# A change to a kernel

A Trainium2 kernel in raw Bass. Each change is traced through the code before it is run; then its result is given, and at the end why.

## The inputs

From the reference program:

~~~python
kernel_name = 'mk_macaron_d2_jaxref_r8_d0eea1'
~~~

The reference program's inputs, by name, type and shape:

~~~text
L0_attn_hidden_states: float32 [16, 512, 128]
L0_attn_Wq: float32 [128, 128]
L0_attn_bq: float32 [128]
L0_attn_Wk: float32 [128, 128]
L0_attn_bk: float32 [128]
L0_attn_Wv: float32 [128, 128]
L0_attn_bv: float32 [128]
L0_attn_Wo: float32 [128, 128]
L0_attn_bo: float32 [128]
L0_attn_ln_w: float32 [128]
L0_attn_ln_b: float32 [128]
L0_ffn_W: float32 [128, 128]
L0_ffn_b: float32 [128]
L0_ffn_V_r: float32 [128, 32]
L0_ffn_C: float32 [128, 32]
L1_attn_Wq: float32 [128, 128]
L1_attn_bq: float32 [128]
L1_attn_Wk: float32 [128, 128]
L1_attn_bk: float32 [128]
L1_attn_Wv: float32 [128, 128]
L1_attn_bv: float32 [128]
L1_attn_Wo: float32 [128, 128]
L1_attn_bo: float32 [128]
L1_attn_src_blocks: int32 [3]
L1_attn_tgt_blocks: int32 [3]
L1_ffn_gate_w: float32 [8, 128]
L1_ffn_w1: float32 [8, 128, 128]
L1_ffn_w2: float32 [8, 128, 128]
L1_ffn_w3: float32 [8, 128, 128]
L1_ffn_w1s: float32 [1, 128, 128]
L1_ffn_w2s: float32 [1, 128, 128]
L1_ffn_w3s: float32 [1, 128, 128]
~~~

## The kernel

This version passes the check below. Parts that the changes do not touch are left out, as marked.

~~~python
from contextlib import ExitStack
import numpy as np
import concourse.bass as bass
from concourse import mybir
F32 = mybir.dt.float32
F32R = mybir.dt.float32r
I32 = mybir.dt.int32
U32 = mybir.dt.uint32
ALU = mybir.AluOpType
ACT = mybir.ActivationFunctionType
AX_X = mybir.AxisListType.X
P = 128
NB = 16
S = 512
TC = S // P
NH = 16
HD = P // NH
NG = 4
ROWS = 32
NE = 8
EX = NE + 1
HALF = S // 2
MASK_BLOCK = 64
NJ = S // MASK_BLOCK
TOKENS_OF_BLOCK = MASK_BLOCK // NH
EPS = 1e-5
RSQRT_GUESS = float(0x5F3759DF)
ADD0 = 3 * HD
VW = HD + 1
NX = 5
QUADS = 3
B_ST, ST_RING = 0, 3
B_SM = 3
B_UT = 4
B_MOE = 5
B_SIDE = 6
WIN = 8
TURN = 12 * WIN
UNITS_SM = 16
JOB = 11
S1_AT = (0, 8, 24, 40)
S2_AT = (48, 64, 80, 88)
S2_MAX_AT = (29, 40, 62, 73)
L1_AT = (16, 32, 56, 72)
L1_MAX_AT = (-4, 7, 18, 51)
SIDE_EVENTS = frozenset("ffn_xt ffn_y p0_xt p0_qkv p0_op turn state rows o_t o_y m_xt m_logits m_gt "
                        "p1_xt p1_qkv p1_op".split())
class Timeline:
    def __init__(self):
        self.marks = []
    def at(self, pos, name, *args):
        self.marks.append((pos, len(self.marks), name, args))
    def close(self):
        self.events, self.no, self.use, count, uses = [], {}, {}, {}, 0
        for _, _, name, args in sorted(self.marks, key=lambda m: m[:2]):
            n = count[name] = count.get(name, -1) + 1
            self.no[(name,) + args] = n
            if name in SIDE_EVENTS:
                self.use[(name,) + args] = uses
                uses += 1
            self.events.append((name, args, n))
        return self
def window(t, start, kind, b, g):
    for i in range(WIN):
        t.at(start + i, "st", kind, b, g, i)
    for kc in range(TC):
        t.at(start + 2 * kc + 3.3, "pv", kind, b, g, kc)
    t.at(start + 10, "uts", kind, b, g)
    t.at(start + 11.3, "turn", kind, b, g)
    if kind == "S1":
        t.at(start + 13.3, "state", b, g)
def max_job(t, start, kind, b, g):
    for u in range(UNITS_SM):
        t.at(start + u * JOB / UNITS_SM + 0.2, "sm", kind, b, g, u)
    t.at(start + JOB + 0.5, "mx", kind, b, g)
    t.at(start + JOB + 1.3, "rows", kind, b, g)
def ffn_events(t, start, b, k):
    t.at(start, "ffn_stats", b, k)
    t.at(start + 1.4, "ffn_xt", b, k)
    t.at(start + 2.4, "ffn_bias", b, k)
    t.at(start + 4.4, "ffn_y", b, k)
def moe_events(t, start, units, b, k):
    t.at(start, "m_stats", b, k)
    t.at(start + 1.4, "m_xt", b, k)
    t.at(start + 4.4, "m_logits", b, k)
    t.at(start + 6.4, "m_probs", b, k)
    t.at(start + 7.4, "m_index", b, k)
    t.at(start + 9.4, "m_gt", b, k)
    for e in range(EX):
        t.at(units + 4 * e - 3, "m_xe", b, k, e)
        for h in range(2):
            t.at(units + 4 * e + 2 * h + 0.5, "m_gu", b, k, e, h)
    for tc in range(TC):
        t.at(units + 4 * EX + 0.5 + tc, "m_down", b, k, tc)
    t.at(units + 4 * EX + 4.5, "m_add", b, k)
def timeline():
    t = Timeline()
    for b in range(NB):
        t0 = b * TURN
        t.at(t0 - 60, "load", b)
        ffn_events(t, t0 - 37, b, 0)
        p = t0 - 32
        t.at(p, "p0_stats", b)
        t.at(p + 1.4, "p0_xt", b)
        t.at(p + 4, "p0_res", b)
        for tc in range(TC):
            t.at(p + 5.4 + tc, "p0_qkv", b, tc)
        t.at(p + 9.6, "p0_squares", b)
        t.at(p + 12, "p0_sums", b)
        for i in range(2):
            t.at(p + 17 + i, "p0_hi", b, i)
        for g, at in enumerate((-12, -10, -5, 2)):
            for i in range(2):
                t.at(t0 + at + i + 0.4, "p0_op", b, g, i)
        for g in range(NG):
            window(t, t0 + S1_AT[g], "S1", b, g)
            window(t, t0 + S2_AT[g], "S2", b, g)
            max_job(t, t0 + S2_MAX_AT[g], "S2", b, g)
            window(t, t0 + 2 * TURN + L1_AT[g], "L1", b, g)
            max_job(t, t0 + 2 * TURN + L1_MAX_AT[g], "L1", b, g)
        o = t0 + TURN + 5
        t.at(o + 0.4, "o_t", b, 0)
        t.at(o + 1.9, "o_y", b, 0)
        ffn_events(t, o + 3, b, 1)
        moe_events(t, o + 8, t0 + TURN + 27, b, 0)
        p = t0 + TURN + 69
        t.at(p, "p1_stats", b)
        t.at(p + 1.4, "p1_xt", b)
        t.at(p + 2, "p1_res", b)
        for tc in range(TC):
            t.at(p + 4.4 + tc, "p1_qkv", b, tc)
        t.at(p + 8, "p1_values", b)
        for i in range(2):
            t.at(p + 8 + i, "p1_hi", b, i)
        for n in range(TC):
            for i in range(2):
                t.at(p + 13.4 + 2 * n + i, "p1_op", b, n, i)
        o = t0 + 2 * TURN + 85
        t.at(o + 0.4, "o_t", b, 1)
        t.at(o + 1.9, "o_y", b, 1)
        if b < NB - 2:
            moe_events(t, t0 + 3 * TURN + 54, t0 + 3 * TURN + 68, b, 1)
            t.at(t0 + 3 * TURN + 111, "store", b)
        else:
            units = o + (17 if b == NB - 1 else 27)
            moe_events(t, o + 3, units, b, 1)
            t.at(units + 43, "store", b)
    return t.close()
def signals(nc, ctx, names):
    return {n: ctx.enter_context(nc.semaphore(n)) for n in names.split()}
def build(nc, x, ffn_wT, ffn_vT, ffn_cT, ffn_b, wqkv0, bqkv0, wo0, bo0, lnw, lnb,
          wqkv1, bqkv1, wo1, bo1, src, tgt, gateT, w13, w2, ident, consts, out):
    line = timeline()
    events, no, use = line.events, line.no, line.use
    with ExitStack() as ctx:
        def sb(name, shape, dt=F32):
            return ctx.enter_context(nc.sbuf_tensor(name, shape, dt))
        ps = ctx.enter_context(nc.psum_tensor("ps", [P, 8, 512], F32))
        gates_dram = [nc.dram_tensor(f"gates_dram{i}", [EX * S], F32).ap() for i in range(2)]
# ... lines 160 to 168 left out
        w13_sb = sb("w13_sb", [P, EX, 2, P])
        w2_sb = sb("w2_sb", [P, EX, P])
        maskb = sb("maskb", [P, NJ])
        X = [sb(f"X{i}", [P, TC, P]) for i in range(NX)]
# ... lines 173 to 175 left out
        O = [sb(f"O{i}", [P, TC, P]) for i in range(2)]
        OT = xT_b
# ... lines 178 to 186 left out
        uts = sb("uts", [P, S])
        mx = sb("mx", [P, TC * NG, ROWS])
# ... lines 189 to 197 left out
        G = sb("G", [P, EX * S])
        gT = sb("gT", [EX, S])
        xe = [sb(f"xe{i}", [P, S]) for i in range(2)]
        th = [sb(f"th{i}", [P, HALF]) for i in range(2)]
        hid = sb("hid", [P, EX, S])
# ... lines 203 to 211 left out
        loaded = ctx.enter_context(nc.semaphore("loaded"))
        zeroed = ctx.enter_context(nc.semaphore("zeroed"))
        prep = ctx.enter_context(nc.semaphore("prep"))
        weff_psum = ctx.enter_context(nc.semaphore("weff_psum"))
        folded = ctx.enter_context(nc.semaphore("folded"))
# ... lines 217 to 236 left out
            def _(sp):
                for dst, source in loads:
                    sp.dma_start(dst, source).then_inc(loaded, 16)
                sp.wait_ge(loaded, 16 * len(loads))
            @setup.gpsimd
            def _(pool):
                zero = [stack0[0][:], stack0[1][:], qstack[:], mx[:], v_tok[:],
                        v_sb[0][0][:], v_sb[0][1][:], v_sb[1][0][:], v_sb[1][1][:]]
                for t in zero:
                    nc.gpsimd.memset(t, 0.0).then_inc(zeroed, 1)
                pool.wait_ge(zeroed, len(zero))
                ones = [stack0[0][:, :, ADD0:ADD0 + 1], v_tok[:, :, :, HD:HD + 1]]
                ones += [v[:, 0:TC * NH * VW].rearrange("p (x e) -> p x e", e=VW)[:, :, HD:HD + 1] for v in v_sb[0]]
                for t in ones:
                    nc.gpsimd.memset(t, 1.0).then_inc(zeroed, 1)
            @setup.tensor
            def _(pe):
                pe.wait_ge(loaded, 16 * len(loads))
                nc.tensor.matmul(ps[:, 0, 0:P], vT, cT, start=True, stop=True).then_inc(weff_psum, 1)
                pe.wait_ge(prep, 5)
                nc.tensor.matmul(ps[:, 1, 0:P], cmat, weff[:], start=True, stop=True)
                nc.tensor.matmul(ps[:, 1, P:P + NE], cmat, gate_w[:], start=True, stop=True)
                nc.tensor.matmul(ps[:, 1, HALF:S], cmat, w13_flat[:, 4 * S:4 * S + HALF], start=True, stop=True)
                nc.tensor.matmul(ps[:, 2, 0:3 * P], cmat, scaled, start=True, stop=True)
                nc.tensor.matmul(ps[:, 3, 0:3 * P], lnb_sb.to_broadcast([P, P]), wqkv[0][:], start=True, stop=True)
                nc.tensor.matmul(ps[:, 0, 0:3 * P], cmat, wqkv[1][:], start=True, stop=True)
                for i in range(4):
                    ins = nc.tensor.matmul(ps[:, 4 + i, :], cmat, w13_flat[:, i * S:(i + 1) * S], start=True, stop=True)
                ins.then_inc(folded, 1)
            @setup.vector
            def _(dve):
                n = [0]
                def link(ins):
                    n[0] += 1
                    ins.then_inc(prep, 1)
                    dve.wait_ge(prep, n[0])
                scale = float(HD) ** -0.5
                dve.wait_ge(loaded, 16 * len(loads))
                link(nc.vector.tensor_scalar(cmat, id_sb[:], -1.0 / P, None, ALU.add))
                link(nc.vector.tensor_scalar(scaled, wqkv[0][:], lnw_sb, None, ALU.mult))
                link(nc.vector.tensor_scalar(wqkv[1][:, 0:P], wqkv[1][:, 0:P], scale, None, ALU.mult))
                link(nc.vector.tensor_scalar(bqkv[1][:, 0:P], bqkv[1][:, 0:P], scale, None, ALU.mult))
                dve.wait_ge(weff_psum, 1)
                link(nc.vector.tensor_tensor(weff[:], ps[:, 0, 0:P], weff[:], ALU.add))
                link(nc.vector.tensor_scalar(bffn[:], bffn[:], 0.5, None, ALU.mult))
                link(nc.vector.tensor_scalar(w2_sb[:], w2_sb[:], 0.25, None, ALU.mult))
                link(nc.vector.tensor_copy(pairs_f, pairs_i))
                own = con[:, 3 * NJ:3 * NJ + 1]
                for r in range(3):
                    link(nc.vector.tensor_scalar(hit[:, r, :], con[:, 2 * NJ:3 * NJ], pairs_f[:, 1, r:r + 1], None,
                                                 ALU.is_equal))
                    link(nc.vector.tensor_scalar(pairs_f[:, 0, r:r + 1], pairs_f[:, 0, r:r + 1], own, None,
                                                 ALU.is_equal))
                    link(nc.vector.tensor_scalar(hit[:, r, :], hit[:, r, :], pairs_f[:, 0, r:r + 1], None, ALU.mult))
                    link(nc.vector.tensor_tensor(maskb[:], con[:, 0:NJ] if r == 0 else maskb[:], hit[:, r, :],
                                                 ALU.max))
                link(nc.vector.tensor_scalar(maskb[:], maskb[:], -1.0, 1e9, ALU.add, ALU.mult))
                for tile, row in zip(stack1, (con[:, NJ:2 * NJ], maskb[:])):
                    link(nc.vector.tensor_copy(tile[:, :, ADD0:ROWS],
                                               row.unsqueeze(1).to_broadcast([P, NH * TC, NJ])))
                dve.wait_ge(folded, 1)
                link(nc.vector.tensor_scalar(weff[:], ps[:, 1, 0:P], 0.5, None, ALU.mult))
                link(nc.vector.tensor_copy(gate_w[:], ps[:, 1, P:P + NE]))
                link(nc.vector.tensor_copy(wqkv[0][:], ps[:, 2, 0:3 * P]))
                link(nc.vector.tensor_tensor(bqkv[0][:], ps[:, 3, 0:3 * P], bqkv[0][:], ALU.add))
                link(nc.vector.tensor_copy(wqkv[1][:], ps[:, 0, 0:3 * P]))
                for i in range(4):
                    link(nc.vector.tensor_copy(w13_flat[:, i * S:(i + 1) * S], ps[:, 4 + i, :]))
                link(nc.vector.tensor_copy(w13_flat[:, 4 * S:4 * S + HALF], ps[:, 1, HALF:S]))
        x_loaded = [ctx.enter_context(nc.semaphore(f"x_loaded{i}")) for i in range(2)]
        stored = [ctx.enter_context(nc.semaphore(f"stored{i}")) for i in range(2)]
        side_full = [ctx.enter_context(nc.semaphore(f"side_full{i}")) for i in range(2)]
        side_read = [ctx.enter_context(nc.semaphore(f"side_read{i}")) for i in range(2)]
        gates_in = [ctx.enter_context(nc.semaphore(f"gates_in{i}")) for i in range(3)]
        sem = signals(nc, ctx, "dve_step pool_step "
                               "st_ready exp_done pv_done ut_copied sm_ready sm_read mx_ready rows_added "
                               "state_hi state_lo o0_part o1_part o_added "
                               "ffn_var ffn_r ffn_biased ffn_done "
                               "p0_var p0_r p0_res p0_squared p0_summed p0_unit p0_hi p0_lo "
                               "p1_var p1_r p1_res p1_hi p1_lo v_moved "
                               "m_var m_r m_shifted m_exped m_indexed m_gated gates_out m_xe m_gu m_tanh m_h m_down "
                               "m_added")
        o_part = (sem["o0_part"], sem["o1_part"])
        x_dram = x.rearrange("b (c p) d -> b p c d", p=P)
        out_dram = out.rearrange("b (c p) d -> b p c d", p=P)
        def side_bank(key):
            return ps[:, B_SIDE + use[key] % 2, :]
        def filled(key):
            return side_full[use[key] % 2], use[key] // 2 + 1
        def read(key):
            return side_read[use[key] % 2], use[key] // 2 + 1
        def full_signal(key):
            return side_full[use[key] % 2]
        def read_signal(key):
            return side_read[use[key] % 2]
        def tok(b):
            return X[b % NX]
        def window_no(kind, b, g):
            return no[("uts", kind, b, g)]
        def job_no(kind, b, g):
            return no[("mx", kind, b, g)]
        def run_no(b, k):
            return no[("m_stats", b, k)]
        def layer(kind):
            return 1 if kind == "L1" else 0
        def values_of(kind, b):
            return v_sb[layer(kind)][b % 2]
# ... lines 344 to 349 left out
                return sem["ffn_done"], no[("ffn_y", b, 1)] + 1
            return sem["o_added"], no[("o_y", b, 1)] + 1
        SM_UNITS = [(j, tc) for tc in range(TC) for j in (2, 0, 3, 1)]
        def play(steps):
            for name, args, n in events:
                if name in steps:
                    steps[name](n, *args)
        block = ctx.enter_context(nc.Block())
        @block.sync
        def _(sp):
            def load(n, b):
                if b >= NX:
                    sp.wait_ge(stored[(b - NX) % 2], 16 * ((b - NX) // 2 + 1))
                sp.dma_start(tok(b)[:], x_dram[b]).then_inc(x_loaded[b % 2], 16)
            def m_gt(n, b, k):
                sp.wait_ge(*read(("m_gt", b, k)))
                sp.dma_start(gates_dram[n % 2].rearrange("(e s) -> e s", e=EX), gT[:]).then_inc(sem["gates_out"], 16)
                sp.wait_ge(sem["gates_out"], 16 * (n + 1))
                if n:
                    sp.wait_ge(sem["m_xe"], EX * n)
                for c in range(3):
                    cols = slice(c * 3 * S, (c + 1) * 3 * S)
                    sp.dma_start(G[:, cols], gates_dram[n % 2][cols].partition_broadcast(P)).then_inc(gates_in[c], 16)
            def p1_values(n, b):
                sp.wait_ge(*read(("p1_qkv", b, TC - 1)))
                v = v_sb[1][b % 2][:, 0:TC * NH * VW].rearrange("p (k g x) -> p k g x", k=TC, g=NG)
                source = v_tok[:].rearrange("p (k q) c e -> p k q (c e)", q=NG)
                for g in range(NG):
                    for q in range(NG):
                        sp.dma_start(v[ROWS * q:ROWS * (q + 1), :, g, :],
                                     source[ROWS * g:ROWS * (g + 1), :, q, :]).then_inc(sem["v_moved"], 16)
            def store(n, b):
                sp.wait_ge(sem["m_added"], run_no(b, 1) + 1)
                sp.dma_start(out_dram[b], tok(b)[:]).then_inc(stored[b % 2], 16)
            play(dict(load=load, m_gt=m_gt, p1_values=p1_values, store=store))
            for i in range(2):
                sp.wait_ge(stored[i], 16 * (NB // 2))
        @block.tensor
        def _(pe):
            def take_side(key):
                if use[key] >= 2:
                    pe.wait_ge(side_read[use[key] % 2], use[key] // 2)
                return side_bank(key)
            def turn_chunks(key, blocks):
                bank = take_side(key)
                for i, t in enumerate(blocks):
                    ins = nc.tensor.transpose(bank[:, i * P:(i + 1) * P], t, id_sb[:])
                ins.then_inc(full_signal(key), 1)
            def project(key, xT, weight, width):
                bank = take_side(key)
# ... lines 400 to 403 left out
            def token_chunks(b):
                return [tok(b)[:, tc, :] for tc in range(TC)]
            def ffn_xt(n, b, k):
                pe.wait_ge(*x_ready(b, k))
                turn_chunks(("ffn_xt", b, k), token_chunks(b))
            def ffn_y(n, b, k):
                pe.wait_ge(*read(("ffn_xt", b, k)))
                project(("ffn_y", b, k), xT_a, weff[:], P)
            def p0_xt(n, b):
                pe.wait_ge(sem["ffn_done"], no[("ffn_y", b, 0)] + 1)
                turn_chunks(("p0_xt", b), token_chunks(b))
            def p1_xt(n, b):
                pe.wait_ge(sem["m_added"], run_no(b, 0) + 1)
                turn_chunks(("p1_xt", b), token_chunks(b))
            def qkv(key, xT, a, tc):
                bank = take_side(key)
                nc.tensor.matmul(bank[:, 0:3 * P], xT[:, tc * P:(tc + 1) * P], wqkv[a][:],
                                 start=True, stop=True).then_inc(full_signal(key), 1)
            def p0_qkv(n, b, tc):
                pe.wait_ge(*read(("p0_xt", b)))
                qkv(("p0_qkv", b, tc), xT_a, 0, tc)
            def p1_qkv(n, b, tc):
                pe.wait_ge(*read(("p1_xt", b)))
                qkv(("p1_qkv", b, tc), xT_b, 1, tc)
# ... lines 428 to 431 left out
            def p1_op(n, b, c, i):
                pe.wait_ge(sem["p1_lo"], 2 * b + i + 1)
                turn_chunks(("p1_op", b, c, i), [stack1[i][:, TC * h:TC * (h + 1), :] for h in range(NG * c, NG * c + NG)])
# ... lines 435 to 464 left out
            def turn(n, kind, b, g):
                pe.wait_ge(sem["ut_copied"], n + 1)
                turn_chunks(("turn", kind, b, g), [uts[:, tc * P:(tc + 1) * P] for tc in range(TC)])
            def state(n, b, g):
                pe.wait_ge(sem["state_lo"], n + 1)
                turn_chunks(("state", b, g), [qstack[:, NG * tc:NG * (tc + 1), :] for tc in range(TC)])
# ... lines 471 to 495 left out
            def m_logits(n, b, k):
                pe.wait_ge(*read(("m_xt", b, k)))
                project(("m_logits", b, k), xT_m[n % 2], gate_w[:], NE)
            def m_gt(n, b, k):
                pe.wait_ge(sem["m_gated"], n + 1)
                bank = take_side(("m_gt", b, k))
                for tc in range(TC):
                    ins = nc.tensor.transpose(bank[0:EX, tc * P:(tc + 1) * P], gate[:, tc, :], id_sb[:])
                ins.then_inc(full_signal(("m_gt", b, k)), 1)
            def m_gu(n, b, k, e, h):
                run = run_no(b, k)
                if h == 0:
                    pe.wait_ge(sem["m_xe"], EX * run + e + 1)
                if e == h == 0 and run:
                    pe.wait_ge(sem["m_added"], run)
                elif n:
                    pe.wait_ge(sem["m_h"], n)
                source = xe[(EX * run + e) % 2][:, HALF * h:HALF * (h + 1)]
                for i in range(2):
                    ins = nc.tensor.matmul(ps[:, B_MOE, HALF * i:HALF * (i + 1)], w13_sb[:, e, i, :], source,
                                           start=True, stop=True)
                ins.then_inc(sem["m_gu"], 1)
            def m_down(n, b, k, tc):
                if tc == 0:
                    pe.wait_ge(sem["m_h"], 2 * EX * (run_no(b, k) + 1))
                for e in range(EX):
                    ins = nc.tensor.matmul(ps[:, B_MOE, tc * P:(tc + 1) * P], hid[:, e, tc * P:(tc + 1) * P],
                                           w2_sb[:, e, :], start=(e == 0), stop=(e == EX - 1))
                ins.then_inc(sem["m_down"], 1)
            play(dict(ffn_xt=ffn_xt, ffn_y=ffn_y, p0_xt=p0_xt, p0_qkv=p0_qkv, p0_op=p0_op, st=st, pv=pv, turn=turn,
                      state=state, sm=sm, rows=rows, o_t=o_t, o_y=o_y, m_xt=m_xt, m_logits=m_logits, m_gt=m_gt,
                      m_gu=m_gu, m_down=m_down, p1_xt=p1_xt, p1_qkv=p1_qkv, p1_op=p1_op))
        @block.scalar
        def _(act):
            def copy_out(key, dst):
                act.wait_ge(*filled(key))
                nc.scalar.activation(dst, side_bank(key), ACT.Copy).then_inc(read_signal(key), 1)
            def ffn_xt(n, b, k):
                copy_out(("ffn_xt", b, k), xT_a[:])
            def p0_xt(n, b):
                copy_out(("p0_xt", b), xT_a[:])
            def p1_xt(n, b):
                copy_out(("p1_xt", b), xT_b[:])
            def o_t(n, b, a):
                copy_out(("o_t", b, a), OT[:])
            def m_xt(n, b, k):
                if n >= 2:
                    act.wait_ge(sem["m_xe"], EX * (n - 1))
                copy_out(("m_xt", b, k), xT_m[n % 2][:])
            def p0_op(n, b, g, i):
                copy_out(("p0_op", b, g, i), (kT, qT)[i][0][:, g * S:(g + 1) * S])
            def p1_op(n, b, c, i):
                key = ("p1_op", b, c, i)
                dst = (kT, qT)[i][1][:].rearrange("p (g c t) -> p c g t", g=NG, c=NH)[:, NG * c:NG * (c + 1), :, :]
                act.wait_ge(*filled(key))
                nc.scalar.activation(dst, side_bank(key).rearrange("p (c g t) -> p c g t", c=NG, g=NG),
                                     ACT.Copy).then_inc(read_signal(key), 1)
            def st(n, kind, b, g, i):
                quad = n // 2
                if n % 2 == 0 and quad >= QUADS:
                    act.wait_ge(sem["pv_done"], quad - QUADS + 1)
                for h in range(2):
                    t = 2 * n + h
                    act.wait_ge(sem["st_ready"], t + 1)
                    nc.scalar.activation(probs[:, quad % QUADS, t % NG, :], ps[:, B_ST + t % ST_RING, :],
                                         ACT.Exp).then_inc(sem["exp_done"], 1)
            def uts_copy(n, kind, b, g):
                act.wait_ge(sem["pv_done"], TC * (n + 1))
                dst, source = uts[:], ps[:, B_UT, :]
                if kind == "L1":
                    dst = dst.rearrange("p (t c) -> p c t", c=NH)
                    source = source.rearrange("p (c t) -> p c t", c=NH)
                nc.scalar.activation(dst, source, ACT.Copy).then_inc(sem["ut_copied"], 1)
            def state(n, b, g):
                copy_out(("state", b, g), qT[0][:, g * S:(g + 1) * S])
            def m_probs(n, b, k):
                act.wait_ge(sem["m_shifted"], n + 1)
                nc.scalar.activation(el[:], el[:], ACT.Exp).then_inc(sem["m_exped"], 1)
            def m_gt(n, b, k):
                key = ("m_gt", b, k)
                act.wait_ge(*filled(key))
                if n:
                    act.wait_ge(sem["gates_out"], 16 * n)
                nc.scalar.activation(gT[:], side_bank(key)[0:EX, :], ACT.Copy).then_inc(read_signal(key), 1)
            def m_gu(n, b, k, e, h):
                act.wait_ge(sem["m_gu"], n + 1)
                nc.scalar.activation(th[n % 2][:], ps[:, B_MOE, 0:HALF], ACT.Tanh, scale=0.5).then_inc(sem["m_tanh"], 1)
            play(dict(ffn_xt=ffn_xt, p0_xt=p0_xt, p1_xt=p1_xt, o_t=o_t, m_xt=m_xt, p0_op=p0_op, p1_op=p1_op, st=st,
                      uts=uts_copy, state=state, m_probs=m_probs, m_gt=m_gt, m_gu=m_gu))
        @block.vector
        def _(dve):
            steps = [0]
            def link(ins):
                steps[0] += 1
                ins.then_inc(sem["dve_step"], 1)
                dve.wait_ge(sem["dve_step"], steps[0])
            def guess(y, v):
                return nc.vector.tensor_scalar(y.bitcast(I32), v.bitcast(I32), -0.5, RSQRT_GUESS, ALU.mult, ALU.add)
# ... lines 594 to 600 left out
            def norm_input(b, mv, nt, signal):
                moments(b, mv)
                link(nc.vector.tensor_scalar(nt[:, 0, :], mv[:, :, 1], EPS, None, ALU.add))
                guess(nt[:, 1, :], nt[:, 0, :]).then_inc(signal, 1)
# ... lines 605 to 628 left out
            def qkv(key, a, tc, r, v_dst):
                dve.wait_ge(*filled(key))
                bank = side_bank(key)
                nc.vector.scalar_tensor_tensor(out=qk[a][:, tc, :], in0=bank[:, 0:2 * P], scalar=r,
                                               in1=bqkv[a][:, 0:2 * P], op0=ALU.mult, op1=ALU.add)
                nc.vector.scalar_tensor_tensor(out=v_dst, in0=bank[:, 2 * P:3 * P].rearrange("p (h d) -> p h d", d=HD),
                                               scalar=r, in1=bqkv[a][:, 2 * P:3 * P].rearrange("p (h d) -> p h d", d=HD),
                                               op0=ALU.mult, op1=ALU.add).then_inc(read_signal(key), 1)
# ... lines 637 to 648 left out
            def heads0(i):
                return stack0[i][:].rearrange("p (c h) e -> p c h e", c=TC)
            def heads1(i):
                return stack1[i][:].rearrange("p (h c) e -> p c h e", c=TC)
            def source_of(a, i):
                off = P if i == 0 else 0
                return qk[a][:, :, off:off + P].rearrange("p c (h d) -> p c h d", d=HD)
            def p0_hi(n, b, i):
                dve.wait_ge(sem["p0_unit"], b + 1)
                nc.vector.tensor_copy(heads0(i)[:, :, :, 0:HD].bitcast(F32R), source_of(0, i)).then_inc(sem["p0_hi"], 1)
            def p1_stats(n, b):
                dve.wait_ge(sem["m_added"], run_no(b, 0) + 1)
                norm_input(b, p1_mv, p1_n, sem["p1_var"])
            def p1_qkv(n, b, tc):
                if tc == 0:
                    dve.wait_ge(sem["p1_r"], b + 1)
                    if b:
                        dve.wait_ge(sem["v_moved"], 16 * 16 * b)
                qkv(("p1_qkv", b, tc), 1, tc, p1_n[:, 1, tc:tc + 1], v_tok[:, :, tc, 0:HD])
            def p1_hi(n, b, i):
                if i == 0:
                    dve.wait_ge(*read(("p1_qkv", b, TC - 1)))
                nc.vector.tensor_copy(heads1(i)[:, :, :, 0:HD].bitcast(F32R), source_of(1, i)).then_inc(sem["p1_hi"], 1)
# ... lines 672 to 709 left out
                dve.wait_ge(sem[("p0_res", "p1_res")[a]], b + 1)
# ... lines 711 to 717 left out
                norm_input(b, m_mv, m_n, sem["m_var"])
            def m_logits(n, b, k):
                key = ("m_logits", b, k)
                dve.wait_ge(sem["m_r"], n + 1)
# ... lines 722 to 728 left out
                                        ALU.subtract).then_inc(sem["m_shifted"], 1)
            def m_probs(n, b, k):
                dve.wait_ge(sem["m_exped"], n + 1)
# ... lines 732 to 734 left out
            def m_index(n, b, k):
# ... lines 736 to 743 left out
                for i in range(2):
                    ins = nc.vector.tensor_tensor(pick[i][:], numbers, idxf[:, :, i:i + 1].to_broadcast([P, TC, NE]),
                                                  ALU.is_equal)
                ins.then_inc(sem["m_indexed"], 1)
            def m_gu(n, b, k, e, h):
                dve.wait_ge(sem["m_tanh"], n + 1)
                link(nc.vector.scalar_tensor_tensor(out=th[n % 2][:], in0=th[n % 2][:], scalar=1.0,
                                                    in1=ps[:, B_MOE, 0:HALF], op0=ALU.add, op1=ALU.mult))
                nc.vector.tensor_tensor(hid[:, e, HALF * h:HALF * (h + 1)], ps[:, B_MOE, HALF:S], th[n % 2][:],
                                        ALU.mult).then_inc(sem["m_h"], 1)
            def m_add(n, b, k):
                dve.wait_ge(sem["m_down"], TC * (n + 1))
                flat = tok(b)[:].rearrange("p c d -> p (c d)")
                nc.vector.tensor_tensor(flat, ps[:, B_MOE, :], flat, ALU.add).then_inc(sem["m_added"], 1)
            play(dict(ffn_stats=ffn_stats, ffn_y=ffn_y, p0_stats=p0_stats, p0_qkv=p0_qkv, p0_sums=p0_sums, p0_hi=p0_hi,
                      p1_stats=p1_stats, p1_qkv=p1_qkv, p1_hi=p1_hi, turn=turn, sm=sm, mx=mx_fill, rows=rows, o_y=o_y,
                      m_stats=m_stats, m_logits=m_logits, m_probs=m_probs, m_index=m_index, m_gu=m_gu, m_add=m_add))
        @block.gpsimd
        def _(pool):
            steps = [0]
            def link(ins):
                steps[0] += 1
                ins.then_inc(sem["pool_step"], 1)
                pool.wait_ge(sem["pool_step"], steps[0])
            def newton(nt):
                v, y, t = nt[:, 0, :], nt[:, 1, :], nt[:, 2, :]
# ... lines 770 to 777 left out
            def wide(tile):
                return tile[:].unsqueeze(1).to_broadcast([P, TC, P])
            def per_token(tile):
                return tile.unsqueeze(2).to_broadcast([P, TC, P])
# ... lines 782 to 797 left out
                nc.gpsimd.tensor_tensor(tok(b)[:], tok(b)[:], wide(bo[0]), ALU.add).then_inc(sem["p0_res"], 1)
# ... lines 799 to 801 left out
            def heads0(i):
                return stack0[i][:].rearrange("p (c h) e -> p c h e", c=TC)
            def heads1(i):
                return stack1[i][:].rearrange("p (h c) e -> p c h e", c=TC)
# ... lines 806 to 825 left out
                pool.wait_ge(sem["p0_hi"], n + 1)
                low_parts(heads0(i), qk_heads(0, i), i, sem["p0_lo"])
            def p1_stats(n, b):
                pool.wait_ge(sem["p1_var"], b + 1)
                newton(p1_n).then_inc(sem["p1_r"], 1)
            def p1_res(n, b):
                pool.wait_ge(*filled(("p1_xt", b)))
                nc.gpsimd.tensor_tensor(tok(b)[:], tok(b)[:], wide(bo[1]), ALU.add).then_inc(sem["p1_res"], 1)
            def p1_hi(n, b, i):
                pool.wait_ge(sem["p1_hi"], n + 1)
# ... lines 836 to 843 left out
            def m_stats(n, b, k):
                pool.wait_ge(sem["m_var"], n + 1)
                newton(m_n).then_inc(sem["m_r"], 1)
            def m_index(n, b, k):
                pool.wait_ge(sem["m_indexed"], n + 1)
# ... lines 849 to 852 left out
                nc.gpsimd.tensor_tensor(gate[:, :, 0:NE], pick[0][:], r.to_broadcast([P, TC, NE]),
                                        ALU.mult).then_inc(sem["m_gated"], 1)
            def m_xe(n, b, k, e):
                run = run_no(b, k)
                if e == 0:
                    pool.wait_ge(*read(("m_xt", b, k)))
                if e % 3 == 0:
                    pool.wait_ge(gates_in[e // 3], 16 * (run + 1))
                if n >= 2:
                    pool.wait_ge(sem["m_gu"], 2 * n - 2)
                nc.gpsimd.tensor_tensor(xe[n % 2][:], xT_m[run % 2][:], G[:, e * S:(e + 1) * S],
                                        ALU.mult).then_inc(sem["m_xe"], 1)
            play(dict(ffn_stats=ffn_stats, ffn_bias=ffn_bias, p0_stats=p0_stats, p0_res=p0_res, p0_squares=p0_squares,
                      p0_sums=p0_sums, p0_hi=p0_hi, p1_stats=p1_stats, p1_res=p1_res, p1_hi=p1_hi, turn=turn,
                      m_stats=m_stats, m_index=m_index, m_xe=m_xe))
def kernel(**inputs):
    import concourse.bacc as bacc
    from concourse.bass_utils import run_bass_kernel_spmd
    a = {k: np.asarray(v) for k, v in inputs.items()}
    def cat(*ws):
        return np.ascontiguousarray(np.concatenate(ws, axis=-1))
    w1 = np.concatenate([a["L1_ffn_w1"], a["L1_ffn_w1s"]], 0)
    w3 = np.concatenate([a["L1_ffn_w3"], a["L1_ffn_w3s"]], 0)
    w2 = np.concatenate([a["L1_ffn_w2"], a["L1_ffn_w2s"]], 0)
    w13 = np.stack([w1, w3], 1).transpose(2, 0, 1, 3).reshape(P, -1)
    own = (np.arange(P) % ROWS) // TOKENS_OF_BLOCK
    blocks = np.arange(NJ)
    static = (np.abs(own[:, None] - blocks) <= 1) | (blocks == 0) | (blocks == NJ - 1)
    consts = np.concatenate([static, own[:, None] == blocks, np.tile(blocks, (P, 1)), own[:, None]], 1)
    arrays = {
        "x": a["L0_attn_hidden_states"],
        "ffn_wT": a["L0_ffn_W"].T, "ffn_vT": a["L0_ffn_V_r"].T, "ffn_cT": a["L0_ffn_C"].T, "ffn_b": a["L0_ffn_b"],
        "wqkv0": cat(a["L0_attn_Wq"], a["L0_attn_Wk"], a["L0_attn_Wv"]),
        "bqkv0": cat(a["L0_attn_bq"], a["L0_attn_bk"], a["L0_attn_bv"]),
        "wo0": a["L0_attn_Wo"], "bo0": a["L0_attn_bo"],
        "lnw": a["L0_attn_ln_w"][:, None], "lnb": a["L0_attn_ln_b"][:, None],
        "wqkv1": cat(a["L1_attn_Wq"].T, a["L1_attn_Wk"].T, a["L1_attn_Wv"].T),
        "bqkv1": cat(a["L1_attn_bq"], a["L1_attn_bk"], a["L1_attn_bv"]),
        "wo1": a["L1_attn_Wo"].T, "bo1": a["L1_attn_bo"],
        "src": a["L1_attn_src_blocks"], "tgt": a["L1_attn_tgt_blocks"],
        "gateT": a["L1_ffn_gate_w"].T, "w13": w13, "w2": w2.transpose(1, 0, 2),
        "ident": np.eye(P, dtype=np.float32), "consts": consts.astype(np.float32),
    }
    arrays = {k: np.ascontiguousarray(v) for k, v in arrays.items()}
    nc = bacc.Bacc("TRN2", target_bir_lowering=False, num_devices=1)
    args = {k: nc.dram_tensor(f"in_{k}", v.shape, mybir.dt.from_np(v.dtype), kind="ExternalInput").ap()
            for k, v in arrays.items()}
    shape = arrays["x"].shape
    args["out"] = nc.dram_tensor("out_0", shape, F32, kind="ExternalOutput").ap()
    build(nc, **args)
    r = run_bass_kernel_spmd(nc, [{f"in_{k}": v for k, v in arrays.items()}], core_ids=[0])
    return r.results[0]["out_0"]
~~~

## The check

Each version is built for the chip and then run in the instruction-level simulator with its race detector on. The run must end, and the outputs must be finite and agree with the reference within bounds. A version can fail by a data race, a semaphore race, a deadlock, NaN or inf, wrong values, a read of memory that it has not written, or a refusal by the build. The simulator fills memory that was never written with NaN and refuses most reads of bytes that still belong to an earlier tile.

## Change 1, to the kernel above

~~~diff
--- before.py
+++ after.py
@@ -32,81 +32,95 @@
 B_ST, ST_RING = 0, 3
 B_SM = 3
 B_UT = 4
-B_MOE = 5
-B_SIDE = 6
+B_SIDE, SIDES = 5, 3
 WIN = 8
 TURN = 12 * WIN
 UNITS_SM = 16
-JOB = 11
+JOB = 10.5
+UNIT = 1.75
 S1_AT = (0, 8, 24, 40)
 S2_AT = (48, 64, 80, 88)
-S2_MAX_AT = (29, 40, 62, 73)
+S2_MAX_AT = (31.5, 42, 63, 73.5)
 L1_AT = (16, 32, 56, 72)
-L1_MAX_AT = (-4, 7, 18, 51)
-SIDE_EVENTS = frozenset("ffn_xt ffn_y p0_xt p0_qkv p0_op turn state rows o_t o_y m_xt m_logits m_gt "
+L1_MAX_AT = (0, 10.5, 21, 52.5)
+SIDE_EVENTS = frozenset("ffn_xt ffn_y p0_xt p0_qkv p0_op turn state rows o_t o_y m_xt m_logits m_gt m_gu m_down "
                         "p1_xt p1_qkv p1_op".split())
+HOP = 0.8
+LAG = {
+    "act": {n: HOP for n in "st ffn_xt p0_xt p1_xt o_t m_xt p0_op p1_op state m_gt m_gu".split()},
+    "dve": {**{n: HOP for n in "sm ffn_y p0_qkv p1_qkv turn rows o_y m_logits m_down m_probs".split()},
+            "m_gu": 2 * HOP},
+    "pool": {**{n: HOP for n in "ffn_stats p0_stats p1_stats m_stats p0_sums p0_hi p1_hi m_index".split()},
+             "turn": 2 * HOP},
+    "sp": {"m_gt": 2 * HOP, "p1_values": HOP},
+    "pe": {},
+}
 class Timeline:
     def __init__(self):
         self.marks = []
     def at(self, pos, name, *args):
         self.marks.append((pos, len(self.marks), name, args))
     def close(self):
-        self.events, self.no, self.use, count, uses = [], {}, {}, {}, 0
-        for _, _, name, args in sorted(self.marks, key=lambda m: m[:2]):
+        self.no, self.use, count, uses = {}, {}, {}, 0
+        numbered = []
+        for pos, i, name, args in sorted(self.marks, key=lambda m: m[:2]):
             n = count[name] = count.get(name, -1) + 1
             self.no[(name,) + args] = n
-            if name in SIDE_EVENTS:
+            if name in SIDE_EVENTS and not (name == "m_down" and args[-1]):
                 self.use[(name,) + args] = uses
                 uses += 1
-            self.events.append((name, args, n))
+            numbered.append((pos, i, name, args, n))
+        self.order = {e: sorted(numbered, key=lambda m: (m[0] + lag.get(m[2], 0), m[1])) for e, lag in LAG.items()}
         return self
 def window(t, start, kind, b, g):
     for i in range(WIN):
         t.at(start + i, "st", kind, b, g, i)
     for kc in range(TC):
         t.at(start + 2 * kc + 3.3, "pv", kind, b, g, kc)
-    t.at(start + 10, "uts", kind, b, g)
-    t.at(start + 11.3, "turn", kind, b, g)
+    t.at(start + 10.2, "uts", kind, b, g)
+    t.at(start + 11.2, "turn", kind, b, g)
     if kind == "S1":
-        t.at(start + 13.3, "state", b, g)
+        t.at(start + 14.2, "state", b, g)
 def max_job(t, start, kind, b, g):
     for u in range(UNITS_SM):
         t.at(start + u * JOB / UNITS_SM + 0.2, "sm", kind, b, g, u)
-    t.at(start + JOB + 0.5, "mx", kind, b, g)
-    t.at(start + JOB + 1.3, "rows", kind, b, g)
+    t.at(start + JOB + 0.6, "mx", kind, b, g)
+    t.at(start + JOB + 1.2, "rows", kind, b, g)
 def ffn_events(t, start, b, k):
     t.at(start, "ffn_stats", b, k)
     t.at(start + 1.4, "ffn_xt", b, k)
     t.at(start + 2.4, "ffn_bias", b, k)
-    t.at(start + 4.4, "ffn_y", b, k)
+    t.at(start + 4.2, "ffn_y", b, k)
 def moe_events(t, start, units, b, k):
     t.at(start, "m_stats", b, k)
     t.at(start + 1.4, "m_xt", b, k)
-    t.at(start + 4.4, "m_logits", b, k)
-    t.at(start + 6.4, "m_probs", b, k)
-    t.at(start + 7.4, "m_index", b, k)
-    t.at(start + 9.4, "m_gt", b, k)
+    t.at(start + 3.8, "m_logits", b, k)
+    t.at(start + 5.2, "m_probs", b, k)
+    t.at(start + 7, "m_index", b, k)
+    t.at(start + 9.2, "m_gt", b, k)
     for e in range(EX):
-        t.at(units + 4 * e - 3, "m_xe", b, k, e)
+        t.at(units + 2 * UNIT * e - 2, "m_xe", b, k, e)
         for h in range(2):
-            t.at(units + 4 * e + 2 * h + 0.5, "m_gu", b, k, e, h)
+            t.at(units + UNIT * (2 * e + h) + 0.5, "m_gu", b, k, e, h)
     for tc in range(TC):
-        t.at(units + 4 * EX + 0.5 + tc, "m_down", b, k, tc)
-    t.at(units + 4 * EX + 4.5, "m_add", b, k)
+        for part in range(2):
+            t.at(units + 2 * UNIT * EX + 1.4 + 2 * tc + part, "m_down", b, k, tc, part)
+def moe_length():
+    return 2 * UNIT * EX + 10
 def timeline():
     t = Timeline()
     for b in range(NB):
         t0 = b * TURN
         t.at(t0 - 60, "load", b)
         ffn_events(t, t0 - 37, b, 0)
-        p = t0 - 32
+        p = t0 - 31.5
         t.at(p, "p0_stats", b)
         t.at(p + 1.4, "p0_xt", b)
         t.at(p + 4, "p0_res", b)
         for tc in range(TC):
-            t.at(p + 5.4 + tc, "p0_qkv", b, tc)
-        t.at(p + 9.6, "p0_squares", b)
-        t.at(p + 12, "p0_sums", b)
+            t.at(p + 4.6 + tc, "p0_qkv", b, tc)
+        t.at(p + 9.4, "p0_squares", b)
+        t.at(p + 11.5, "p0_sums", b)
         for i in range(2):
             t.at(p + 17 + i, "p0_hi", b, i)
         for g, at in enumerate((-12, -10, -5, 2)):
@@ -121,37 +135,36 @@
         o = t0 + TURN + 5
         t.at(o + 0.4, "o_t", b, 0)
         t.at(o + 1.9, "o_y", b, 0)
-        ffn_events(t, o + 3, b, 1)
-        moe_events(t, o + 8, t0 + TURN + 27, b, 0)
-        p = t0 + TURN + 69
+        ffn_events(t, o + 3.2, b, 1)
+        moe_events(t, o + 8.5, t0 + TURN + 30, b, 0)
+        p = t0 + TURN + 72
         t.at(p, "p1_stats", b)
         t.at(p + 1.4, "p1_xt", b)
-        t.at(p + 2, "p1_res", b)
+        t.at(p + 2.4, "p1_res", b)
         for tc in range(TC):
-            t.at(p + 4.4 + tc, "p1_qkv", b, tc)
+            t.at(p + 4.2 + tc, "p1_qkv", b, tc)
         t.at(p + 8, "p1_values", b)
         for i in range(2):
-            t.at(p + 8 + i, "p1_hi", b, i)
-        for n in range(TC):
-            for i in range(2):
-                t.at(p + 13.4 + 2 * n + i, "p1_op", b, n, i)
+            t.at(p + 8.2 + i, "p1_hi", b, i)
+            for n in range(TC):
+                t.at(p + 11.4 + 4 * i + n, "p1_op", b, n, i)
         o = t0 + 2 * TURN + 85
         t.at(o + 0.4, "o_t", b, 1)
         t.at(o + 1.9, "o_y", b, 1)
         if b < NB - 2:
-            moe_events(t, t0 + 3 * TURN + 54, t0 + 3 * TURN + 68, b, 1)
-            t.at(t0 + 3 * TURN + 111, "store", b)
+            units = t0 + 3 * TURN + 72
+            moe_events(t, t0 + 3 * TURN + 54, units, b, 1)
         else:
             units = o + (17 if b == NB - 1 else 27)
-            moe_events(t, o + 3, units, b, 1)
-            t.at(units + 43, "store", b)
+            moe_events(t, o + 3.2, units, b, 1)
+        t.at(units + moe_length(), "store", b)
     return t.close()
 def signals(nc, ctx, names):
     return {n: ctx.enter_context(nc.semaphore(n)) for n in names.split()}
 def build(nc, x, ffn_wT, ffn_vT, ffn_cT, ffn_b, wqkv0, bqkv0, wo0, bo0, lnw, lnb,
           wqkv1, bqkv1, wo1, bo1, src, tgt, gateT, w13, w2, ident, consts, out):
     line = timeline()
-    events, no, use = line.events, line.no, line.use
+    order, no, use = line.order, line.no, line.use
     with ExitStack() as ctx:
         def sb(name, shape, dt=F32):
             return ctx.enter_context(nc.sbuf_tensor(name, shape, dt))
@@ -305,8 +318,8 @@
                 link(nc.vector.tensor_copy(w13_flat[:, 4 * S:4 * S + HALF], ps[:, 1, HALF:S]))
         x_loaded = [ctx.enter_context(nc.semaphore(f"x_loaded{i}")) for i in range(2)]
         stored = [ctx.enter_context(nc.semaphore(f"stored{i}")) for i in range(2)]
-        side_full = [ctx.enter_context(nc.semaphore(f"side_full{i}")) for i in range(2)]
-        side_read = [ctx.enter_context(nc.semaphore(f"side_read{i}")) for i in range(2)]
+        side_full = [ctx.enter_context(nc.semaphore(f"side_full{i}")) for i in range(SIDES)]
+        side_read = [ctx.enter_context(nc.semaphore(f"side_read{i}")) for i in range(SIDES)]
         gates_in = [ctx.enter_context(nc.semaphore(f"gates_in{i}")) for i in range(3)]
         sem = signals(nc, ctx, "dve_step pool_step "
                                "st_ready exp_done pv_done ut_copied sm_ready sm_read mx_ready rows_added "
@@ -314,21 +327,20 @@
                                "ffn_var ffn_r ffn_biased ffn_done "
                                "p0_var p0_r p0_res p0_squared p0_summed p0_unit p0_hi p0_lo "
                                "p1_var p1_r p1_res p1_hi p1_lo v_moved "
-                               "m_var m_r m_shifted m_exped m_indexed m_gated gates_out m_xe m_gu m_tanh m_h m_down "
-                               "m_added")
+                               "m_var m_r m_shifted m_exped m_indexed m_gated gates_out m_xe m_tanh")
         o_part = (sem["o0_part"], sem["o1_part"])
         x_dram = x.rearrange("b (c p) d -> b p c d", p=P)
         out_dram = out.rearrange("b (c p) d -> b p c d", p=P)
         def side_bank(key):
-            return ps[:, B_SIDE + use[key] % 2, :]
+            return ps[:, B_SIDE + use[key] % SIDES, :]
         def filled(key):
-            return side_full[use[key] % 2], use[key] // 2 + 1
+            return side_full[use[key] % SIDES], use[key] // SIDES + 1
         def read(key):
-            return side_read[use[key] % 2], use[key] // 2 + 1
+            return side_read[use[key] % SIDES], use[key] // SIDES + 1
         def full_signal(key):
-            return side_full[use[key] % 2]
+            return side_full[use[key] % SIDES]
         def read_signal(key):
-            return side_read[use[key] % 2]
+            return side_read[use[key] % SIDES]
         def tok(b):
             return X[b % NX]
         def window_no(kind, b, g):
@@ -350,8 +362,9 @@
                 return sem["ffn_done"], no[("ffn_y", b, 1)] + 1
             return sem["o_added"], no[("o_y", b, 1)] + 1
         SM_UNITS = [(j, tc) for tc in range(TC) for j in (2, 0, 3, 1)]
-        def play(steps):
-            for name, args, n in events:
+        gu_of = {no[("m_xe",) + key[1:4]]: key for key in use if key[0] == "m_gu" and key[4] == 1}
+        def play(engine, steps):
+            for _, _, name, args, n in order[engine]:
                 if name in steps:
                     steps[name](n, *args)
         block = ctx.enter_context(nc.Block())
@@ -379,16 +392,16 @@
                         sp.dma_start(v[ROWS * q:ROWS * (q + 1), :, g, :],
                                      source[ROWS * g:ROWS * (g + 1), :, q, :]).then_inc(sem["v_moved"], 16)
             def store(n, b):
-                sp.wait_ge(sem["m_added"], run_no(b, 1) + 1)
+                sp.wait_ge(*read(("m_down", b, 1, TC - 1, 0)))
                 sp.dma_start(out_dram[b], tok(b)[:]).then_inc(stored[b % 2], 16)
-            play(dict(load=load, m_gt=m_gt, p1_values=p1_values, store=store))
+            play("sp", dict(load=load, m_gt=m_gt, p1_values=p1_values, store=store))
             for i in range(2):
                 sp.wait_ge(stored[i], 16 * (NB // 2))
         @block.tensor
         def _(pe):
             def take_side(key):
-                if use[key] >= 2:
-                    pe.wait_ge(side_read[use[key] % 2], use[key] // 2)
+                if use[key] >= SIDES:
+                    pe.wait_ge(side_read[use[key] % SIDES], use[key] // SIDES)
                 return side_bank(key)
             def turn_chunks(key, blocks):
                 bank = take_side(key)
@@ -413,7 +426,7 @@
                 pe.wait_ge(sem["ffn_done"], no[("ffn_y", b, 0)] + 1)
                 turn_chunks(("p0_xt", b), token_chunks(b))
             def p1_xt(n, b):
-                pe.wait_ge(sem["m_added"], run_no(b, 0) + 1)
+                pe.wait_ge(*read(("m_down", b, 0, TC - 1, 0)))
                 turn_chunks(("p1_xt", b), token_chunks(b))
             def qkv(key, xT, a, tc):
                 bank = take_side(key)
@@ -503,26 +516,26 @@
                     ins = nc.tensor.transpose(bank[0:EX, tc * P:(tc + 1) * P], gate[:, tc, :], id_sb[:])
                 ins.then_inc(full_signal(("m_gt", b, k)), 1)
             def m_gu(n, b, k, e, h):
-                run = run_no(b, k)
+                run, key = run_no(b, k), ("m_gu", b, k, e, h)
                 if h == 0:
                     pe.wait_ge(sem["m_xe"], EX * run + e + 1)
-                if e == h == 0 and run:
-                    pe.wait_ge(sem["m_added"], run)
-                elif n:
-                    pe.wait_ge(sem["m_h"], n)
+                bank = take_side(key)
                 source = xe[(EX * run + e) % 2][:, HALF * h:HALF * (h + 1)]
                 for i in range(2):
-                    ins = nc.tensor.matmul(ps[:, B_MOE, HALF * i:HALF * (i + 1)], w13_sb[:, e, i, :], source,
+                    ins = nc.tensor.matmul(bank[:, HALF * i:HALF * (i + 1)], w13_sb[:, e, i, :], source,
                                            start=True, stop=True)
-                ins.then_inc(sem["m_gu"], 1)
-            def m_down(n, b, k, tc):
-                if tc == 0:
-                    pe.wait_ge(sem["m_h"], 2 * EX * (run_no(b, k) + 1))
-                for e in range(EX):
-                    ins = nc.tensor.matmul(ps[:, B_MOE, tc * P:(tc + 1) * P], hid[:, e, tc * P:(tc + 1) * P],
-                                           w2_sb[:, e, :], start=(e == 0), stop=(e == EX - 1))
-                ins.then_inc(sem["m_down"], 1)
-            play(dict(ffn_xt=ffn_xt, ffn_y=ffn_y, p0_xt=p0_xt, p0_qkv=p0_qkv, p0_op=p0_op, st=st, pv=pv, turn=turn,
+                ins.then_inc(full_signal(key), 1)
+            def m_down(n, b, k, tc, part):
+                key = ("m_down", b, k, tc, 0)
+                if part == 0:
+                    pe.wait_ge(*read(("m_gu", b, k, NE, tc // 2)))
+                    take_side(key)
+                for e in ((0, 1, 2, 3, 4), (5, 6, 7, 8))[part]:
+                    ins = nc.tensor.matmul(side_bank(key)[:, 0:P], hid[:, e, tc * P:(tc + 1) * P], w2_sb[:, e, :],
+                                           start=(e == 0), stop=(e == EX - 1))
+                if part == 1:
+                    ins.then_inc(full_signal(key), 1)
+            play("pe", dict(ffn_xt=ffn_xt, ffn_y=ffn_y, p0_xt=p0_xt, p0_qkv=p0_qkv, p0_op=p0_op, st=st, pv=pv, turn=turn,
                       state=state, sm=sm, rows=rows, o_t=o_t, o_y=o_y, m_xt=m_xt, m_logits=m_logits, m_gt=m_gt,
                       m_gu=m_gu, m_down=m_down, p1_xt=p1_xt, p1_qkv=p1_qkv, p1_op=p1_op))
         @block.scalar
@@ -578,9 +591,11 @@
                     act.wait_ge(sem["gates_out"], 16 * n)
                 nc.scalar.activation(gT[:], side_bank(key)[0:EX, :], ACT.Copy).then_inc(read_signal(key), 1)
             def m_gu(n, b, k, e, h):
-                act.wait_ge(sem["m_gu"], n + 1)
-                nc.scalar.activation(th[n % 2][:], ps[:, B_MOE, 0:HALF], ACT.Tanh, scale=0.5).then_inc(sem["m_tanh"], 1)
-            play(dict(ffn_xt=ffn_xt, p0_xt=p0_xt, p1_xt=p1_xt, o_t=o_t, m_xt=m_xt, p0_op=p0_op, p1_op=p1_op, st=st,
+                key = ("m_gu", b, k, e, h)
+                act.wait_ge(*filled(key))
+                nc.scalar.activation(th[n % 2][:], side_bank(key)[:, 0:HALF], ACT.Tanh,
+                                     scale=0.5).then_inc(sem["m_tanh"], 1)
+            play("act", dict(ffn_xt=ffn_xt, p0_xt=p0_xt, p1_xt=p1_xt, o_t=o_t, m_xt=m_xt, p0_op=p0_op, p1_op=p1_op, st=st,
                       uts=uts_copy, state=state, m_probs=m_probs, m_gt=m_gt, m_gu=m_gu))
         @block.vector
         def _(dve):
@@ -657,7 +672,7 @@
                 dve.wait_ge(sem["p0_unit"], b + 1)
                 nc.vector.tensor_copy(heads0(i)[:, :, :, 0:HD].bitcast(F32R), source_of(0, i)).then_inc(sem["p0_hi"], 1)
             def p1_stats(n, b):
-                dve.wait_ge(sem["m_added"], run_no(b, 0) + 1)
+                dve.wait_ge(*read(("m_down", b, 0, TC - 1, 0)))
                 norm_input(b, p1_mv, p1_n, sem["p1_var"])
             def p1_qkv(n, b, tc):
                 if tc == 0:
@@ -746,18 +761,22 @@
                                                   ALU.is_equal)
                 ins.then_inc(sem["m_indexed"], 1)
             def m_gu(n, b, k, e, h):
+                key = ("m_gu", b, k, e, h)
                 dve.wait_ge(sem["m_tanh"], n + 1)
                 link(nc.vector.scalar_tensor_tensor(out=th[n % 2][:], in0=th[n % 2][:], scalar=1.0,
-                                                    in1=ps[:, B_MOE, 0:HALF], op0=ALU.add, op1=ALU.mult))
-                nc.vector.tensor_tensor(hid[:, e, HALF * h:HALF * (h + 1)], ps[:, B_MOE, HALF:S], th[n % 2][:],
-                                        ALU.mult).then_inc(sem["m_h"], 1)
-            def m_add(n, b, k):
-                dve.wait_ge(sem["m_down"], TC * (n + 1))
-                flat = tok(b)[:].rearrange("p c d -> p (c d)")
-                nc.vector.tensor_tensor(flat, ps[:, B_MOE, :], flat, ALU.add).then_inc(sem["m_added"], 1)
-            play(dict(ffn_stats=ffn_stats, ffn_y=ffn_y, p0_stats=p0_stats, p0_qkv=p0_qkv, p0_sums=p0_sums, p0_hi=p0_hi,
+                                                    in1=side_bank(key)[:, 0:HALF], op0=ALU.add, op1=ALU.mult))
+                nc.vector.tensor_tensor(hid[:, e, HALF * h:HALF * (h + 1)], side_bank(key)[:, HALF:S], th[n % 2][:],
+                                        ALU.mult).then_inc(read_signal(key), 1)
+            def m_down(n, b, k, tc, part):
+                if part == 0:
+                    return
+                key = ("m_down", b, k, tc, 0)
+                dve.wait_ge(*filled(key))
+                nc.vector.tensor_tensor(tok(b)[:, tc, :], side_bank(key)[:, 0:P], tok(b)[:, tc, :],
+                                        ALU.add).then_inc(read_signal(key), 1)
+            play("dve", dict(ffn_stats=ffn_stats, ffn_y=ffn_y, p0_stats=p0_stats, p0_qkv=p0_qkv, p0_sums=p0_sums, p0_hi=p0_hi,
                       p1_stats=p1_stats, p1_qkv=p1_qkv, p1_hi=p1_hi, turn=turn, sm=sm, mx=mx_fill, rows=rows, o_y=o_y,
-                      m_stats=m_stats, m_logits=m_logits, m_probs=m_probs, m_index=m_index, m_gu=m_gu, m_add=m_add))
+                      m_stats=m_stats, m_logits=m_logits, m_probs=m_probs, m_index=m_index, m_gu=m_gu, m_down=m_down))
         @block.gpsimd
         def _(pool):
             steps = [0]
@@ -859,10 +878,10 @@
                 if e % 3 == 0:
                     pool.wait_ge(gates_in[e // 3], 16 * (run + 1))
                 if n >= 2:
-                    pool.wait_ge(sem["m_gu"], 2 * n - 2)
+                    pool.wait_ge(*filled(gu_of[n - 2]))
                 nc.gpsimd.tensor_tensor(xe[n % 2][:], xT_m[run % 2][:], G[:, e * S:(e + 1) * S],
                                         ALU.mult).then_inc(sem["m_xe"], 1)
-            play(dict(ffn_stats=ffn_stats, ffn_bias=ffn_bias, p0_stats=p0_stats, p0_res=p0_res, p0_squares=p0_squares,
+            play("pool", dict(ffn_stats=ffn_stats, ffn_bias=ffn_bias, p0_stats=p0_stats, p0_res=p0_res, p0_squares=p0_squares,
                       p0_sums=p0_sums, p0_hi=p0_hi, p1_stats=p1_stats, p1_res=p1_res, p1_hi=p1_hi, turn=turn,
                       m_stats=m_stats, m_index=m_index, m_xe=m_xe))
 def kernel(**inputs):
~~~

### Trace

1. The diff, hunk by hunk.
- Constants: `B_MOE = 5` goes, and the side ring becomes banks 5, 6, 7 (`SIDES = 3`). `m_gu` and `m_down` join `SIDE_EVENTS`, and schedule positions move.
- `LAG` and `close`: each engine gets its own sorted order. `m_down` has a use number only for part 0.
- `moe_events`: `m_gu` is spaced 1.75, `m_down` becomes two parts per `tc`, and `m_add` is gone.
- `timeline`: p0, p1 and MoE positions move, and `store` sits at `units + moe_length()`.
- Semaphores: `side_full` and `side_read` are three each. `m_gu`, `m_h`, `m_down` and `m_added` are removed.
- `gu_of`, `play(engine, steps)`.
- `sp` store, PE `p1_xt` and DVE `p1_stats` wait on the read of the last `m_down`.
- PE `m_gu`, `m_down`: side banks and new waits.
- ACT `m_gu`: waits `filled(key)` and writes `th[n % 2]`.
- DVE `m_gu`, `m_down`: read side banks and signal `side_read`.
- Pool `m_xe`: waits `filled(gu_of[n - 2])`.

2. Names. `m_down` key `(b, k, tc, 0)` is what `use` holds, because `args[-1]` is 0. `gu_of` uses `key[1:4]` = (b, k, e), which matches `no[("m_xe", b, k, e)]`. All lookups resolve.

3. Bank counting. Use u takes bank 5 + u % 3. Uses 0, 1, 2 do not wait; use 3 waits for `side_read[0] >= 1`; use 7 waits for `side_read[1] >= 2`. Could ACT and DVE increments on one `side_read` swap? The filling of u+3 waits for the reading of u, so they are chained. Closed by `take_side`.

4. Split `m_down`. Can three other side uses fall between part 0 and part 1, so that `take_side` waits for a bank not yet signalled? Positions mod 96, k=0: part pairs (62.9, 63.9), (64.9, 65.9), (66.9, 67.9), (68.9, 69.9). In the first pair lie `ffn_y` 63.2 and `m_gt` 63.2, two uses. The second has at most `p0_xt` at 65.9, the third `turn` 67.2, the fourth `p0_qkv` 69.1. For k=1: (8.9, 9.9) has `ffn_xt` 9.6; (10.9, 11.9) has `turn` 11.2 and `rows` 11.7; (12.9, 13.9) none; (14.9, 15.9) at most `m_xt`. The most is two, so a third use never blocks an open group. The open group owns its whole bank, so no other `start=True` clears its written-bits.

5. `hid`. `m_down` tc=0 waits for the read of `m_gu` e=8, h=0; tc=2 for h=1. Earlier `hid` writes precede these on the FIFO DVE, and a `link` wait stands in each trip. The next run writes `hid` only after `m_tanh`, which follows a filled `m_gu`, which PE issues after the earlier `m_down` matmuls; the Trainium skill (TensorE: Matmul & The Clock Gate) states that matmuls finish in program order. Closed.

6. `xe`. Trip n of `m_xe` overwrites `xe[n % 2]`, last read by both halves of trip n-2. The `filled` of h=1 covers both. Closed by `pool.wait_ge(*filled(gu_of[n - 2]))`.

7. `tok(b)`. The four DVE adds are in order and the last one's `read` serves `p1_xt`, `p1_stats` and `store`. Each operation has one PSUM input and one SBUF input, which is legal.

8. `th[n % 2]`. ACT: `act.wait_ge(*filled(key))`, then it writes `th[n % 2]`. DVE trip n-2 updates `th[n % 2]` in place and then reads it for `hid`, finishing with `side_read`. What makes ACT trip n come after DVE trip n-2? In the old code PE waited for `m_h >= n`, so filling n came after all DVE trips up to n-1. That wait is removed. Now PE trip n waits only for the reading of use u-3. If `m_gu` trips n-2, n-1, n hold uses u-2, u-1, u, that is trip n-3 or another side use before trip n-2. It says nothing about DVE trip n-2.

9. Are there such consecutive uses? Last run, b=15, k=1: t0 = 1440, o = 1440 + 192 + 85 = 1717, units = 1734. The `m_gu` positions are 1734.5, 1736.25, 1738, ... 1764.25. Apart from this run's `m_down`, which comes after them, the other side events of b=15 end before that: the last L1 `turn` is at 1632 + 72 + 11.2 = 1715.2, `o_y` at 1718.9, `m_xt` at 1721.6, `m_logits` at 1724, `m_gt` at 1729.4. The run of b=14 has its last `m_down` at 1687.9. So the 18 `m_gu` uses are consecutive. Call them v to v+17.
- Trips 0 to 2 of this run fill v, v+1, v+2; v+2 waits for the reading of v-1, the `m_gt` use.
- ACT for v+2 writes the same `th` as DVE for v. Nothing makes it wait for v's read.
- Middle trip v+9: PE waits for read v+6; DVE on v+7 shares that `th` and may be running.
- Last, v+17: PE waits for read v+14; v+15 is the shared one.

10. Could another wait give the order? PE with h=0 waits for `m_xe`, and pool's waits there are on `side_full`, a PE signal, at e=0 on the read of `m_xt`, an ACT signal, and at e=0, 3 and 6 on `gates_in`, raised by the DMAs of `sp`. `m_tanh` goes from ACT to DVE only. In the steady state `sm` events stand between, and their PE/DVE exchange may order things (the `sm` bodies are left out). After 1734.5 there are none: the last `max_job` is L1 at 1632 + 52.5, ending at 1695. No `st`, `uts` or `state` remains either. On ACT nothing but tanh follows. No path from DVE trip n-2 to ACT trip n exists.

11. A similar gap appears earlier: b=14, k=1 has `m_gu` at 1666, 1667.75, 1669.5, with no S2 job or side event between them, since no b=16 or 17 exists.

12. Engine orders. DVE places `m_gu` 1.6 late, others 0.8. At 84.75 `m_gu` sits on DVE at 86.35, after `rows` (85.2, at 86.0). `rows` is the very next use, so PE fills it without needing that `m_gu` read. ACT's tanh is at 85.55, ahead of its copies of 85.4 at 86.2. No cycle in this crowded spot. Several bodies (`x_ready`, `rows`, `turn`, `o_y`, `low_parts`) are left out, so a cycle elsewhere is not excluded.

13. Forecast. Bank rotation, split groups, `hid` and `xe` close. The `th` double buffer lost its only return order with `m_h`: two buffers under a ring of three banks. ACT's write of trip n and DVE's in-place update and read of trip n-2 are unordered in the last run on every schedule, so the race detector should report a data race. A deadlock in unseen lines is only a possibility.

Verdict before the run: it fails with a data race (chance of passing: 6 in 100).

### Result

The version failed with a data race.

~~~text
RaceCondition: Single-core race (core 0)
WRITE(th0) without proper synchronization with prior op READ(th0) which is DVE instruction #321, but this WRITE is only synchronized with DVE instructions through #319.
Prior Instruction I-33263 : DVE TensorTensor wait:S[dve_step]>=56 out=[dt.float32@hid_set+3584:[[4608, 128], [1, 256]]] in=[dt.float32@ps_set+3840:[[4096, 128], [1, 256]], dt.float32@th0_set:[[256, 128], [1, 256]]] op=AluOpType.mult  update:S[side_read2]++1
[cut]
~~~

## Trying a fix

Step 8 found this. The earlier op, DVE #321, reads `th0`; `hid_set+3584` makes it e=7, h=0, and `ps_set+3840` is bank 7. Its `side_read2` increment is what ACT lacks before trip n's write, which is ordered only through #319.

~~~diff
--- before.py
+++ after.py
@@ -364,4 +364,5 @@
         SM_UNITS = [(j, tc) for tc in range(TC) for j in (2, 0, 3, 1)]
         gu_of = {no[("m_xe",) + key[1:4]]: key for key in use if key[0] == "m_gu" and key[4] == 1}
+        gu_keys = [key for key in use if key[0] == "m_gu"]
         def play(engine, steps):
             for _, _, name, args, n in order[engine]:
@@ -594,4 +595,6 @@
                 key = ("m_gu", b, k, e, h)
                 act.wait_ge(*filled(key))
+                if n >= 2:
+                    act.wait_ge(*read(gu_keys[n - 2]))
                 nc.scalar.activation(th[n % 2][:], side_bank(key)[:, 0:HALF], ACT.Tanh,
                                      scale=0.5).then_inc(sem["m_tanh"], 1)
~~~

`use` is filled in event order, so `gu_keys[n - 2]` is trip n-2, and its `side_read` follows both DVE uses of that `th`. Later increments of that semaphore follow the counted one through `take_side`. Within a run DVE trip n-2 stands at 1.6 and ACT trip n at 3.5 + 0.8 = 4.3, so a wait cycle is unlikely. No SBUF is added. A second fault in left-out bodies or the moved schedule is the main risk. Chance of passing: 80 in 100.

The patched version passed the check.

The run confirms that this wait closes the reported race and that no second fault or wait cycle shows in the checker; the patched version was not run on a chip. It is a cure. Tanh n may no longer start before DVE trip n-2 has read `th`, and since ACT is in order, its later instructions queue behind that wait; this is the overlap given up. The ring of three banks stays whole.

## Why change 1 failed

The rule that decides: a buffer written again after two trips needs an order from its last read to that write. It comes from the code and the message; the Trainium skill's architecture page says that engines run in parallel and that unsynchronised access is a real hazard. Before the change PE supplied it: `pe.wait_ge(sem["m_h"], n)` preceded the fill that ACT awaits. A chip could be harmed too: `hid` could take overwritten values.

The trace in hindsight. Step 8 decided it: the loss of `m_h` leaves two `th` buffers under three banks. Steps 9 and 11 found real gaps, but not the reported one: 30 or 31 earlier runs with 18 links each exceed `dve_step` 56 before the runs that those steps name. The first run fits. There trips 14, 15 and 16 sit at 151, 152.75 and 154.5 with no side use between, after trip 13 at 149.25, `rows` at 149.7 and `state` at 150.2. Fill 14 waits for trip 13's read; fills 15 and 16 wait for those of `rows` and `state`.

Step 10's "In the steady state `sm` events stand between" does not cover the first run, which steps 9 to 11 did not look at. The L1 job that later fills this place in the turn does not exist yet, so the `sm` jobs around trips 14 to 16 end by 148.5 and resume from 159. The sentence is also too wide for the steady state itself: from 84 to 96 of each turn no `sm` event stands, and there the fills of the side ring give the order.

Step 12 is false in "others 0.8": on DVE the stats steps, `p0_sums`, `p0_hi`, `p1_hi`, `mx` and `m_index` have no lag in `LAG`. The positions that step 12 compares are right.

Step 12's doubt about a cycle in left-out bodies is settled for the checker by the patched version, whose schedule is the same. The closings in steps 3 to 7 also stand in that version, which passed.

To carry over. When a change drops a completion wait, as here where a producer moves from one shared bank to a longer ring, check every buffer that the old wait also protected. Here two `th` buffers needed the read of trip n-2, while the three-bank ring gave only that of use u-3.
